# Scratch memset on the Pool queue between the indirect embedding gathers

A Trainium2 kernel in raw Bass, reviewed for correctness before it was run.

## The reference

~~~python
import numpy as np
import jax
import jax.numpy as jnp
def _softmax(x, axis=-1):
    return jax.nn.softmax(x, axis=axis)
def _gelu(x):
    return jax.nn.gelu(x, approximate=True)
def _silu(x):
    return jax.nn.silu(x)
def _sigmoid(x):
    return jax.nn.sigmoid(x)
def _layernorm(x, axis=-1, eps=1e-05):
    m = jnp.mean(x, axis=axis, keepdims=True)
    v = jnp.var(x, axis=axis, keepdims=True)
    return (x - m) / jnp.sqrt(v + eps)
def _scatter_add(tgt, idx, src, axis=0):
    return tgt.at[idx].add(src)
def _segment_sum(src, seg, n):
    return jax.ops.segment_sum(src, seg, n)
kernel_name = 'mk_dlrm_tower_d1_rec_r8_764e8f'
def setup_inputs(seed: int=0):
    np.random.seed(seed)
    _w = jnp.asarray
    def _rec_inputs():
        import jax
        import jax.numpy as jnp
        _tk = jax.random.key(seed)
        ids = jnp.stack([jax.random.randint(jax.random.fold_in(_tk, 200 + f), (2048,), 0, v, jnp.int32) for f, v in enumerate([12500, 12500, 1000, 1000, 12500, 125000, 1000, 12500, 1000, 1000, 12500, 12500, 1000, 12500, 1250, 1000, 12500, 1250, 12500, 1000, 1250, 1250, 1000, 1000, 1000, 1000])], axis=1)
        tbl_0 = 0.05 * jax.random.normal(jax.random.fold_in(_tk, 500 + 0), (12500, 128), jnp.float32)
        tbl_1 = 0.05 * jax.random.normal(jax.random.fold_in(_tk, 500 + 1), (12500, 128), jnp.float32)
        tbl_2 = 0.05 * jax.random.normal(jax.random.fold_in(_tk, 500 + 2), (1000, 128), jnp.float32)
        tbl_3 = 0.05 * jax.random.normal(jax.random.fold_in(_tk, 500 + 3), (1000, 128), jnp.float32)
        tbl_4 = 0.05 * jax.random.normal(jax.random.fold_in(_tk, 500 + 4), (12500, 128), jnp.float32)
        tbl_5 = 0.05 * jax.random.normal(jax.random.fold_in(_tk, 500 + 5), (125000, 128), jnp.float32)
        tbl_6 = 0.05 * jax.random.normal(jax.random.fold_in(_tk, 500 + 6), (1000, 128), jnp.float32)
        tbl_7 = 0.05 * jax.random.normal(jax.random.fold_in(_tk, 500 + 7), (12500, 128), jnp.float32)
        tbl_8 = 0.05 * jax.random.normal(jax.random.fold_in(_tk, 500 + 8), (1000, 128), jnp.float32)
        tbl_9 = 0.05 * jax.random.normal(jax.random.fold_in(_tk, 500 + 9), (1000, 128), jnp.float32)
        tbl_10 = 0.05 * jax.random.normal(jax.random.fold_in(_tk, 500 + 10), (12500, 128), jnp.float32)
        tbl_11 = 0.05 * jax.random.normal(jax.random.fold_in(_tk, 500 + 11), (12500, 128), jnp.float32)
        tbl_12 = 0.05 * jax.random.normal(jax.random.fold_in(_tk, 500 + 12), (1000, 128), jnp.float32)
        tbl_13 = 0.05 * jax.random.normal(jax.random.fold_in(_tk, 500 + 13), (12500, 128), jnp.float32)
        tbl_14 = 0.05 * jax.random.normal(jax.random.fold_in(_tk, 500 + 14), (1250, 128), jnp.float32)
        tbl_15 = 0.05 * jax.random.normal(jax.random.fold_in(_tk, 500 + 15), (1000, 128), jnp.float32)
        tbl_16 = 0.05 * jax.random.normal(jax.random.fold_in(_tk, 500 + 16), (12500, 128), jnp.float32)
        tbl_17 = 0.05 * jax.random.normal(jax.random.fold_in(_tk, 500 + 17), (1250, 128), jnp.float32)
        tbl_18 = 0.05 * jax.random.normal(jax.random.fold_in(_tk, 500 + 18), (12500, 128), jnp.float32)
        tbl_19 = 0.05 * jax.random.normal(jax.random.fold_in(_tk, 500 + 19), (1000, 128), jnp.float32)
        tbl_20 = 0.05 * jax.random.normal(jax.random.fold_in(_tk, 500 + 20), (1250, 128), jnp.float32)
        tbl_21 = 0.05 * jax.random.normal(jax.random.fold_in(_tk, 500 + 21), (1250, 128), jnp.float32)
        tbl_22 = 0.05 * jax.random.normal(jax.random.fold_in(_tk, 500 + 22), (1000, 128), jnp.float32)
        tbl_23 = 0.05 * jax.random.normal(jax.random.fold_in(_tk, 500 + 23), (1000, 128), jnp.float32)
        tbl_24 = 0.05 * jax.random.normal(jax.random.fold_in(_tk, 500 + 24), (1000, 128), jnp.float32)
        tbl_25 = 0.05 * jax.random.normal(jax.random.fold_in(_tk, 500 + 25), (1000, 128), jnp.float32)
        _rk = jax.random.fold_in(_tk, 7)
        r_dense_features = -0.000520686 + 1.00062 * jax.random.normal(jax.random.fold_in(_rk, 101), (2048, 128), jnp.float32)
        W_top1 = 0.0405887 * jax.random.normal(jax.random.fold_in(_tk, 801), (607, 512), jnp.float32)
        W_top2 = 0.0441942 * jax.random.normal(jax.random.fold_in(_tk, 802), (512, 256), jnp.float32)
        W_top3 = 0.0625 * jax.random.normal(jax.random.fold_in(_tk, 803), (256, 1), jnp.float32)
        b_top1 = jnp.zeros((512,), jnp.float32)
        b_top2 = jnp.zeros((256,), jnp.float32)
        return (r_dense_features, ids, tbl_0, tbl_1, tbl_2, tbl_3, tbl_4, tbl_5, tbl_6, tbl_7, tbl_8, tbl_9, tbl_10, tbl_11, tbl_12, tbl_13, tbl_14, tbl_15, tbl_16, tbl_17, tbl_18, tbl_19, tbl_20, tbl_21, tbl_22, tbl_23, tbl_24, tbl_25, W_top1, b_top1, W_top2, b_top2, W_top3)
    r_dense_features, ids, tbl_0, tbl_1, tbl_2, tbl_3, tbl_4, tbl_5, tbl_6, tbl_7, tbl_8, tbl_9, tbl_10, tbl_11, tbl_12, tbl_13, tbl_14, tbl_15, tbl_16, tbl_17, tbl_18, tbl_19, tbl_20, tbl_21, tbl_22, tbl_23, tbl_24, tbl_25, W_top1, b_top1, W_top2, b_top2, W_top3 = _rec_inputs()
    def _L0_rec_setup():
        import jax, jax.numpy as jnp
        import numpy as np
        B, F, D = (2048, 26, 128)
        key = jax.random.key(seed)
        k1, k2 = jax.random.split(key)
        dense_features = jax.random.normal(k1, (B, D), dtype=jnp.float32)
        sparse_features = jax.random.normal(k2, (B, F, D), dtype=jnp.float32)
        return {'dense_features': dense_features, 'sparse_features': sparse_features}
    _L0_rec_all = _L0_rec_setup()
    _L0_rec_in = {k: v for k, v in _L0_rec_all.items() if k in ()}
    del _L0_rec_all
    return {'r_dense_features': r_dense_features, 'ids': ids, 'tbl_0': tbl_0, 'tbl_1': tbl_1, 'tbl_2': tbl_2, 'tbl_3': tbl_3, 'tbl_4': tbl_4, 'tbl_5': tbl_5, 'tbl_6': tbl_6, 'tbl_7': tbl_7, 'tbl_8': tbl_8, 'tbl_9': tbl_9, 'tbl_10': tbl_10, 'tbl_11': tbl_11, 'tbl_12': tbl_12, 'tbl_13': tbl_13, 'tbl_14': tbl_14, 'tbl_15': tbl_15, 'tbl_16': tbl_16, 'tbl_17': tbl_17, 'tbl_18': tbl_18, 'tbl_19': tbl_19, 'tbl_20': tbl_20, 'tbl_21': tbl_21, 'tbl_22': tbl_22, 'tbl_23': tbl_23, 'tbl_24': tbl_24, 'tbl_25': tbl_25, 'W_top1': W_top1, 'b_top1': b_top1, 'W_top2': W_top2, 'b_top2': b_top2, 'W_top3': W_top3}
def reference(r_dense_features, ids, tbl_0, tbl_1, tbl_2, tbl_3, tbl_4, tbl_5, tbl_6, tbl_7, tbl_8, tbl_9, tbl_10, tbl_11, tbl_12, tbl_13, tbl_14, tbl_15, tbl_16, tbl_17, tbl_18, tbl_19, tbl_20, tbl_21, tbl_22, tbl_23, tbl_24, tbl_25, W_top1, b_top1, W_top2, b_top2, W_top3):
    import jax
    import jax.numpy as jnp
    def _L0_rec_ref(dense_features, sparse_features):
        import jax, jax.numpy as jnp
        import numpy as np
        B, F, D = (2048, 26, 128)
        combined = jnp.concatenate([dense_features[:, None, :], sparse_features], axis=1)
        interactions = jnp.einsum('bfd,bgd->bfg', combined, combined)
        iu0, iu1 = np.triu_indices(F + 1, k=1)
        interactions_flat = interactions[:, iu0, iu1]
        return jnp.concatenate([dense_features, interactions_flat], axis=1)
    e = jnp.stack([tbl_0[ids[:, 0]], tbl_1[ids[:, 1]], tbl_2[ids[:, 2]], tbl_3[ids[:, 3]], tbl_4[ids[:, 4]], tbl_5[ids[:, 5]], tbl_6[ids[:, 6]], tbl_7[ids[:, 7]], tbl_8[ids[:, 8]], tbl_9[ids[:, 9]], tbl_10[ids[:, 10]], tbl_11[ids[:, 11]], tbl_12[ids[:, 12]], tbl_13[ids[:, 13]], tbl_14[ids[:, 14]], tbl_15[ids[:, 15]], tbl_16[ids[:, 16]], tbl_17[ids[:, 17]], tbl_18[ids[:, 18]], tbl_19[ids[:, 19]], tbl_20[ids[:, 20]], tbl_21[ids[:, 21]], tbl_22[ids[:, 22]], tbl_23[ids[:, 23]], tbl_24[ids[:, 24]], tbl_25[ids[:, 25]]], axis=1)
    z = _L0_rec_ref(r_dense_features, e)
    z = z.reshape(z.shape[0], -1)
    h = jnp.concatenate([z, r_dense_features], axis=1)
    h = jnp.maximum(h @ W_top1 + b_top1, 0.0)
    h = jnp.maximum(h @ W_top2 + b_top2, 0.0)
    y = h @ W_top3
    return y
_drawn_inputs = setup_inputs
def setup_inputs(seed=0):
    import zlib
    import numpy as np
    out = dict(_drawn_inputs(seed))
    spreads = {'b_top1': (0.0, 0.1), 'b_top2': (0.0, 0.1)}
    factors = {}
    for name, (base, spread) in spreads.items():
        noise = np.random.default_rng([zlib.crc32(name.encode()), seed]).standard_normal(out[name].shape)
        drawn = base * np.exp(spread * noise) if base else spread * noise
        out[name] = jnp.asarray(drawn.astype(out[name].dtype))
    for name, factor in factors.items():
        out[name] = (out[name] * factor).astype(out[name].dtype)
    return out
~~~

## The kernel before

This version passed the check below.

~~~python
from contextlib import ExitStack
import concourse.bass as bass
from concourse import mybir
F32 = mybir.dt.float32
F32R = mybir.dt.float32r
F16 = mybir.dt.float16
I32 = mybir.dt.int32
ALU = mybir.AluOpType
ACT = mybir.ActivationFunctionType
P = 128
HOT = (2, 3, 8, 9, 22, 23, 24, 25)
HOT_TABLE = 1000
HOT_ROWS = 8
HOT_P = HOT_TABLE // HOT_ROWS
NF = 26
FEATS = NF + 1
COLD = tuple(f for f in range(NF) if f not in HOT)
ORDER = (0,) + tuple(f + 1 for f in COLD) + tuple(f + 1 for f in HOT)
STEP = FEATS + 1
PER_STEP = 14
PAIR_ROWS = (FEATS - 1) * PER_STEP
def pair_rows():
    number, n = {}, 0
    for a in range(FEATS):
        for b in range(a + 1, FEATS):
            number[a, b] = n
            n += 1
    out, seen = [], set()
    for g in range(FEATS - 1):
        for k in range(1, PER_STEP + 1):
            i, j = divmod(STEP * g + k, FEATS)
            a, b = sorted((ORDER[i], ORDER[j]))
            if a == b or (a, b) in seen:
                out.append(-1)
            else:
                seen.add((a, b))
                out.append(number[a, b])
    assert len(seen) == n
    return out
def dlrm_tower(nc, dense, ids, hot_ids, tables, w_pairs, w_dense, w_dense2, b1, w2, b2, w3, y):
    B, D = dense.shape
    H1, H2 = w2.shape
    TILES = B // P
    UNITS = TILES // 2
    UNIT = 2 * P
    NH, NC = len(HOT), len(COLD)
    M1, M2 = H1 // P, H2 // P
    LAYERS = M1 + M2 + 1
    HOT_PAIRS = NH // 2
    assert D == P and NH % 2 == 0 and HOT_PAIRS == 4
    COLD_RUNS = [list(range(r, min(r + 4, NC + 1))) for r in range(0, NC + 1, 4)]
    RUNS = len(COLD_RUNS)
    assert RUNS == 5
    ROWS = 32
    GROUP = 4
    CHUNKS = 4
    GROUPS = P // GROUP // CHUNKS
    PITCH = P
    WIDE = GROUP * FEATS
    TALL = ROWS * (GROUP - 1) + FEATS
    PQ = -(-PAIR_ROWS // P)
    K1 = PQ + 1
    LAST_ROWS = PAIR_ROWS - (PQ - 1) * P
    ONEHOTS = 3
    BANKS = 3
    def fills(u):
        even, odd = 2 * u, 2 * u + 1
        out = [("hot", u, 0), ("cold", even, 0), ("cold", even, 1), ("hot", u, 1), ("cold", even, 2),
               ("cold", even, 3), ("hot", u, 2), ("cold", even, 4)]
        if u:
            out.append(("z", odd - 2, 0))
        out += [("hot", u, 3)] + [("cold", odd, r) for r in range(RUNS)]
        return out + [("z", even, 0)]
    FILLS = [fill for u in range(UNITS) for fill in fills(u)] + [("z", TILES - 1, 0)]
    NUMBER = {fill: n for n, fill in enumerate(FILLS)}
    def turned_up_to(kind, t, r):
        return sum(fill[0] != "hot" for fill in FILLS[:NUMBER[kind, t, r] + 1])
    with ExitStack() as ctx:
        def sb(name, shape, dt=F32):
            return ctx.enter_context(nc.sbuf_tensor(name, shape, dt))
        def ps(name, shape, dt=F32):
            return ctx.enter_context(nc.psum_tensor(name, shape, dt))
        def sem(name):
            return ctx.enter_context(nc.semaphore(name))
        idx = sb("idx", [P, TILES, NF], I32)
        hot_idx = sb("hot_idx", [HOT_P, NH, UNIT], I32)
        ident = sb("ident", [P, P])
        row_of = sb("row_of", [HOT_P, HOT_ROWS], I32)
        emb = sb("emb", [P, 2, NC + 1, D])
        xT = sb("xT", [P, 2, P, ROWS])
        with nc.sbuf_tensor("stage", [HOT_P, NH, HOT_ROWS * D], F32) as stage:
            pass
        hot_low = sb("hot_low", [HOT_P, NH, HOT_ROWS * D], F32R)
        hot_high = sb("hot_high", [HOT_P, NH, HOT_ROWS * D], F32R)
        with nc.sbuf_tensor("ones", [P, P], F32) as ones:
            pass
        onehot = [sb(f"onehot{i}", [HOT_P, HOT_ROWS, UNIT], F32R) for i in range(ONEHOTS)]
        zg = [sb(f"zg{a}", [P, FEATS, ROWS]) for a in range(2)]
        zf = sb("zf", [P, ROWS * FEATS])
        zc = sb("zc", [P, PQ * P])
        z_high = sb("z_high", [P, K1, UNIT], F32R)
        z_low = sb("z_low", [P, K1, UNIT], F32R)
        with nc.sbuf_tensor("wz", [P, K1, H1], F32) as wz:
            pass
        wz_low = sb("wz_low", [P, K1, H1], F32R)
        wz_high = sb("wz_high", [P, K1, H1], F32R)
        with nc.sbuf_tensor("w2s", [P, M1, H2], F32) as w2s:
            pass
        w2_low = sb("w2_low", [P, M1, H2], F32R)
        w2_high = sb("w2_high", [P, M1, H2], F32R)
        w3s = sb("w3s", [P, M2])
        b1s = sb("b1s", [P, M1])
        b2s = sb("b2s", [P, M2])
        with nc.sbuf_tensor("wd2", [P, H1], F32) as wd2:
            pass
        h1_high = sb("h1_high", [P, M1, UNIT], F32R)
        h1_low = sb("h1_low", [P, M1, UNIT], F32R)
        h1 = sb("h1", [P, 2, UNIT])
        h2 = sb("h2", [P, M2, UNIT])
        y_sb = sb("y_sb", [P, TILES])
        t_ps = [ps(f"t_ps{i}", [P, 4, P]) for i in range(BANKS)]
        g_ps = [ps(f"g_ps{i}", [P, GROUPS, PITCH]) for i in range(2)]
        h_ps = ps("h_ps", [P, 512])
        idx_landed = sem("idx_landed")
        hot_idx_landed = [sem(f"hot_idx_landed{a}") for a in range(2)]
        dense_landed = [sem(f"dense_landed{a}") for a in range(2)]
        gathered = [[sem(f"gathered{a}_{r}") for r in range(RUNS)] for a in range(2)]
        table_landed = [sem(f"table_landed{h}") for h in range(NH)]
        w1_landed = sem("w1_landed")
        small_landed = sem("small_landed")
        ones_set = sem("ones_set")
        ident_ready = sem("ident_ready")
        rows_numbered = sem("rows_numbered")
        pads_zero = sem("pads_zero")
        zg_zero = sem("zg_zero")
        wd_summed = sem("wd_summed")
        weights_high = sem("weights_high")
        weights_cut = sem("weights_cut")
        table_high = sem("table_high")
        table_cut = sem("table_cut")
        onehot_ready = sem("onehot_ready")
        looked_up = sem("looked_up")
        turned = sem("turned")
        emptied = sem("emptied")
        gram_done = sem("gram_done")
        out_act = sem("out_act")
        out_dve = sem("out_dve")
        z_turned = sem("z_turned")
        z_packed = sem("z_packed")
        z_cut = sem("z_cut")
        dense_high = sem("dense_high")
        dense_cut = sem("dense_cut")
        h_done = sem("h_done")
        h_ready = sem("h_ready")
        h_cut = sem("h_cut")
        y_done = sem("y_done")
        y_copied = sem("y_copied")
        y_stored = sem("y_stored")
        block = ctx.enter_context(nc.Block())
        dense_tiles = dense.rearrange("(p t) d -> p t d", t=TILES)
        def weight_chunk(i):
            if i < K1:
                rows = LAST_ROWS if i == PQ - 1 else P
                return wz_high[0:rows, i, :], wz_low[0:rows, i, :], wz[0:rows, i, :]
            return w2_high[:, i - K1, :], w2_low[:, i - K1, :], w2s[:, i - K1, :]
        def z_fills(n):
            return sum(fill[0] == "z" for fill in FILLS[:n + 1])
        def gram_out(t, j, c):
            own = g_ps[c % 2][ROWS * j:ROWS * j + FEATS, :, FEATS * j:FEATS * (j + 1)]
            to = zg[t % 2][ROWS * j:ROWS * j + FEATS, :, GROUPS * c:GROUPS * (c + 1)]
            return to, own.rearrange("r n g -> r g n")
        ACT_PARTS = (0, 1, 2)
        DVE_PARTS = (3,)
        @block.sync
        def _(sp):
            sp.dma_start(idx[:], ids.rearrange("(p t) f -> p t f", t=TILES)).then_inc(idx_landed, 16)
            def load_hot_idx(u, a):
                four = hot_ids[4 * a:4 * (a + 1), UNIT * u:UNIT * (u + 1)]
                sp.dma_start(hot_idx[:, 4 * a:4 * (a + 1), :], four.unsqueeze(0).to_broadcast([HOT_P, 4, UNIT])
                             ).then_inc(hot_idx_landed[a], 16)
            def load_dense(t):
                sp.dma_start(emb[:, t % 2, 0, :], dense_tiles[:, t, :]).then_inc(dense_landed[t % 2], 16)
            load_hot_idx(0, 0)
            load_hot_idx(0, 1)
            for h, f in enumerate(HOT):
                sp.dma_start(stage[:, h, :], tables[f].rearrange("(p k) d -> p (k d)", k=HOT_ROWS)
                             ).then_inc(table_landed[h], 16)
                if h == 1:
                    load_dense(0)
                    load_dense(1)
            sp.dma_start(wz[:, 0:PQ - 1, :], w_pairs[0:(PQ - 1) * P, :].rearrange("(q p) n -> p q n", p=P)
                         ).then_inc(w1_landed, 16)
            sp.dma_start(wz[0:LAST_ROWS, PQ - 1, :], w_pairs[(PQ - 1) * P:PAIR_ROWS, :]).then_inc(w1_landed, 16)
            sp.dma_start(wz[:, PQ, :], w_dense).then_inc(w1_landed, 16)
            sp.dma_start(wd2[:], w_dense2).then_inc(w1_landed, 16)
            sp.dma_start(w2s[:], w2.rearrange("(m p) n -> p m n", p=P)).then_inc(small_landed, 16)
            with nc.allow_non_contiguous_dma(reason="a few hundred words, once"):
                sp.dma_start(b1s[:], b1.rearrange("(m p) -> p m", p=P)).then_inc(small_landed, 16)
                sp.dma_start(b2s[:], b2.rearrange("(m p) -> p m", p=P)).then_inc(small_landed, 16)
                sp.dma_start(w3s[:], w3.rearrange("(m p) o -> p (m o)", p=P)).then_inc(small_landed, 16)
            for t in range(2, TILES):
                sp.wait_ge(turned, turned_up_to("cold", t - 2, 0))
                load_dense(t)
                if t % 2 == 0:
                    for a in range(2):
                        sp.wait_ge(onehot_ready, NH * (t // 2 - 1) + 4 * (a + 1))
                        load_hot_idx(t // 2, a)
            sp.wait_ge(y_copied, UNITS)
            y_rows = y.rearrange("(n j t) o -> j n (t o)", j=GROUP, t=TILES)
            for j in range(GROUP):
                sp.dma_start(y_rows[j], y_sb[ROWS * j:ROWS * (j + 1), :]).then_inc(y_stored, 16)
            sp.wait_ge(y_stored, 16 * GROUP)
        @block.gpsimd
        def _(pool):
            pool.memset(ones[:], 1.0).then_inc(ones_set, 1)
            pool.wait_ge(ones_set, 1)
            pool.affine_select(out=ident[:], in_=ones[:], compare_op=ALU.is_equal, fill=0.0, base=0,
                               pattern=[[-1, P]], channel_multiplier=1).then_inc(ident_ready, 1)
            pool.iota(row_of[:], [[1, HOT_ROWS]], base=0, channel_multiplier=HOT_ROWS).then_inc(rows_numbered, 1)
            pool.wait_ge(idx_landed, 16)
            for t in range(TILES):
                for r in range(RUNS):
                    if t >= 2:
                        pool.wait_ge(turned, turned_up_to("cold", t - 2, r))
                    for place in COLD_RUNS[r]:
                        if place:
                            f = COLD[place - 1]
                            pool.indirect_dma_start(
                                emb[:, t % 2, place, :], None, tables[f][:, :],
                                bass.IndirectOffsetOnAxis(ap=idx[:, t, f:f + 1], axis=0)
                            ).then_inc(gathered[t % 2][r], 16)
        @block.tensor
        def _(pe):
            def begin(fill):
                n = NUMBER[fill]
                if n >= BANKS:
                    pe.wait_ge(emptied, n - BANKS + 1)
                    if FILLS[n - BANKS][0] == "z":
                        pe.wait_ge(z_cut, z_fills(n - BANKS))
                return t_ps[n % BANKS]
            def look_up(u, h):
                c = h // 2
                bank = begin(("hot", u, c)) if h % 2 == 0 else t_ps[NUMBER["hot", u, c] % BANKS]
                if u == 0:
                    pe.wait_ge(table_cut, h + 1)
                pe.wait_ge(onehot_ready, NH * u + h + 1)
                out = bank[:, 2 * (h % 2):2 * (h % 2) + 2, :].rearrange("d a s -> d (a s)")
                for part in (hot_low, hot_high):
                    for k in range(HOT_ROWS):
                        last = pe.matmul(out, part[:, h, P * k:P * (k + 1)], onehot[(NH * u + h) % ONEHOTS][:, k, :],
                                         start=(part is hot_low and k == 0),
                                         stop=(part is hot_high and k == HOT_ROWS - 1))
                last.then_inc(looked_up, 1)
            def turn(t, r):
                bank = begin(("cold", t, r))
                if r == 0:
                    pe.wait_ge(dense_landed[t % 2], 16 * (t // 2 + 1))
                pe.wait_ge(gathered[t % 2][r], 16 * (len(COLD_RUNS[r]) - (r == 0)) * (t // 2 + 1))
                for n, place in enumerate(COLD_RUNS[r]):
                    last = pe.transpose(bank[:, n, :], emb[:, t % 2, place, :], ident[:])
                last.then_inc(turned, 1)
            def gram(t, c):
                n = CHUNKS * t + c
                if c == 0:
                    pe.wait_ge(emptied, max(NUMBER["cold", t, RUNS - 1], NUMBER["hot", t // 2, HOT_PAIRS - 1]) + 1)
                    if t == 0:
                        pe.wait_ge(pads_zero, 1)
                if n >= 2:
                    pe.wait_ge(out_act, n - 1)
                    pe.wait_ge(out_dve, n - 1)
                for i in range(GROUPS):
                    s0 = GROUP * (GROUPS * c + i)
                    four = xT[:, t % 2, s0:s0 + GROUP, :]
                    last = pe.matmul(g_ps[c % 2][0:TALL, i, 0:WIDE], four.rearrange("d s f -> d (s f)")[:, 0:TALL],
                                     four[:, :, 0:FEATS], start=True, stop=True)
                last.then_inc(gram_done, 1)
            def turn_z(t):
                bank = begin(("z", t, 0))
                pe.wait_ge(z_packed, t + 1)
                for q in range(PQ):
                    last = pe.transpose(bank[:, q, :], zc[:, P * q:P * (q + 1)], ident[:])
                last.then_inc(turned, 1)
            def in_parts(out, w_high, w_low, x_high, x_low, start, stop):
                pe.matmul(out, w_low, x_high, start=start, stop=False)
                pe.matmul(out, w_high, x_low, start=False, stop=False)
                return pe.matmul(out, w_high, x_high, start=False, stop=stop)
            def layer(u, i):
                out = h_ps[:, 0:UNIT]
                if i == 0:
                    pe.wait_ge(z_cut, 2 * u + 2)
                    pe.wait_ge(dense_cut, u + 1)
                    if u == 0:
                        pe.wait_ge(weights_cut, K1 + M1)
                        pe.wait_ge(small_landed, 64)
                    else:
                        pe.wait_ge(y_copied, u)
                else:
                    pe.wait_ge(h_ready, (LAYERS - 1) * u + i)
                if i < M1:
                    cols = slice(P * i, P * (i + 1))
                    for q in range(K1):
                        rows = LAST_ROWS if q == PQ - 1 else P
                        last = in_parts(out, wz_high[0:rows, q, cols], wz_low[0:rows, q, cols],
                                        z_high[0:rows, q, :], z_low[0:rows, q, :], q == 0, q == K1 - 1)
                    last.then_inc(h_done, 1)
                elif i < M1 + M2:
                    cols = slice(P * (i - M1), P * (i - M1 + 1))
                    pe.wait_ge(h_cut, M1 * (u + 1))
                    for k in range(M1):
                        last = in_parts(out, w2_high[:, k, cols], w2_low[:, k, cols], h1_high[:, k, :],
                                        h1_low[:, k, :], k == 0, k == M1 - 1)
                    last.then_inc(h_done, 1)
                else:
                    for tile in range(2):
                        for c in range(M2):
                            last = pe.matmul(h_ps[:, tile:tile + 1], h2[:, c, P * tile:P * (tile + 1)],
                                             w3s[:, c:c + 1], start=(c == 0), stop=(c == M2 - 1))
                    last.then_inc(y_done, 1)
            pe.wait_ge(ident_ready, 1)
            for u in range(UNITS):
                even, odd = 2 * u, 2 * u + 1
                look_up(u, 0)
                look_up(u, 1)
                turn(even, 0)
                turn(even, 1)
                look_up(u, 2)
                look_up(u, 3)
                turn(even, 2)
                turn(even, 3)
                look_up(u, 4)
                look_up(u, 5)
                turn(even, 4)
                if u:
                    turn_z(even - 1)
                look_up(u, 6)
                look_up(u, 7)
                turn(odd, 0)
                turn(odd, 1)
                for c in range(CHUNKS):
                    gram(even, c)
                    if u:
                        layer(u - 1, c)
                    if c < 3:
                        turn(odd, 2 + c)
                gram(odd, 0)
                gram(odd, 1)
                if u:
                    layer(u - 1, 4)
                gram(odd, 2)
                turn_z(even)
                if u:
                    layer(u - 1, 5)
                gram(odd, 3)
                if u:
                    layer(u - 1, 6)
            turn_z(TILES - 1)
            for i in range(LAYERS):
                layer(UNITS - 1, i)
        @block.vector
        def _(dve):
            def one_hot(u, h):
                if h % 4 == 0:
                    dve.wait_ge(hot_idx_landed[h // 4], 16 * (u + 1))
                n = NH * u + h
                if n >= ONEHOTS:
                    dve.wait_ge(looked_up, n - ONEHOTS + 1)
                here = hot_idx[:, h, :].unsqueeze(1).to_broadcast([HOT_P, HOT_ROWS, UNIT])
                rows = row_of[:].unsqueeze(2).to_broadcast([HOT_P, HOT_ROWS, UNIT])
                dve.tensor_tensor(onehot[n % ONEHOTS][:], here, rows, ALU.is_equal).then_inc(onehot_ready, 1)
            def cut_table(h):
                dve.wait_ge(table_high, h + 1)
                dve.tensor_tensor(hot_low[:, h, :], stage[:, h, :], hot_high[:, h, :].bitcast(F32),
                                  ALU.subtract).then_inc(table_cut, 1)
            def cut_weights(i):
                high, low, whole = weight_chunk(i)
                dve.wait_ge(weights_high, i + 1)
                dve.tensor_tensor(low, whole, high.bitcast(F32), ALU.subtract).then_inc(weights_cut, 1)
            def copy_gram(t, c):
                if t == 0 and c == 0:
                    dve.wait_ge(zg_zero, 1)
                dve.wait_ge(gram_done, CHUNKS * t + c + 1)
                for j in DVE_PARTS:
                    last = dve.tensor_copy(*gram_out(t, j, c))
                last.then_inc(out_dve, 1)
            def pack(t):
                dve.wait_ge(out_act, CHUNKS * (t + 1))
                dve.wait_ge(out_dve, CHUNKS * (t + 1))
                dve.transpose(zf[:].rearrange("p (f g) -> p g f", g=FEATS), zg[t % 2][:]).then_inc(z_turned, 1)
                dve.wait_ge(z_turned, t + 1)
                if t:
                    dve.wait_ge(turned, turned_up_to("z", t - 1, 0))
                dve.tensor_copy(zc[:, 0:PAIR_ROWS].rearrange("p (g k) -> p g k", k=PER_STEP),
                                zf[:, 0:STEP * (FEATS - 1)].rearrange("p (g c) -> p g c", c=STEP)[:, :, 1:PER_STEP + 1]
                                ).then_inc(z_packed, 1)
            def cut_z(t):
                half = slice(P * (t % 2), P * (t % 2 + 1))
                bank = t_ps[NUMBER["z", t, 0] % BANKS]
                dve.wait_ge(emptied, NUMBER["z", t, 0] + 1)
                dve.tensor_tensor(z_low[:, 0:PQ, half], bank[:, 0:PQ, :], z_high[:, 0:PQ, half].bitcast(F32),
                                  ALU.subtract).then_inc(z_cut, 1)
            def cut_dense(u):
                dve.wait_ge(dense_high, u + 1)
                dve.tensor_tensor(z_low[:, PQ, :].rearrange("d (a j n) -> d a j n", a=2, j=GROUP),
                                  xT[:, :, :, 0].rearrange("d a (n j) -> d a j n", j=GROUP),
                                  z_high[:, PQ, :].bitcast(F32).rearrange("d (a j n) -> d a j n", a=2, j=GROUP),
                                  ALU.subtract).then_inc(dense_cut, 1)
            def cut_h(u, i):
                dve.wait_ge(h_ready, (LAYERS - 1) * u + i + 1)
                dve.tensor_tensor(h1_low[:, i, :], h1[:, i % 2, :], h1_high[:, i, :].bitcast(F32),
                                  ALU.subtract).then_inc(h_cut, 1)
            dve.wait_ge(rows_numbered, 1)
            one_hot(0, 0)
            dve.memset(zc[:, PAIR_ROWS:], 0.0)
            for a in range(2):
                last = dve.memset(xT[:, a, :, FEATS:ROWS], 0.0)
            last.then_inc(pads_zero, 1)
            for a in range(2):
                last = dve.memset(zg[a][:], 0.0)
            last.then_inc(zg_zero, 1)
            cut_table(0)
            for h in range(1, 3):
                one_hot(0, h)
                cut_table(h)
            cut_table(3)
            for u in range(UNITS):
                even, odd = 2 * u, 2 * u + 1
                if u:
                    pack(even - 1)
                one_hot(u, 3)
                if u == 0:
                    cut_table(4)
                one_hot(u, 4)
                if u == 0:
                    cut_table(5)
                one_hot(u, 5)
                if u == 0:
                    cut_table(6)
                one_hot(u, 6)
                if u == 0:
                    cut_table(7)
                one_hot(u, 7)
                if u:
                    cut_z(even - 1)
                if u + 1 < UNITS:
                    one_hot(u + 1, 0)
                copy_gram(even, 0)
                if u:
                    cut_h(u - 1, 0)
                copy_gram(even, 1)
                if u + 1 < UNITS:
                    one_hot(u + 1, 1)
                if u:
                    cut_h(u - 1, 1)
                copy_gram(even, 2)
                if u:
                    cut_h(u - 1, 2)
                copy_gram(even, 3)
                if u:
                    cut_h(u - 1, 3)
                pack(even)
                cut_dense(u)
                copy_gram(odd, 0)
                copy_gram(odd, 1)
                if u + 1 < UNITS:
                    one_hot(u + 1, 2)
                copy_gram(odd, 2)
                cut_z(even)
                copy_gram(odd, 3)
                if u == 0:
                    dve.wait_ge(w1_landed, 64)
                    dve.tensor_tensor(wz[:, PQ, :], wz[:, PQ, :], wd2[:], ALU.add).then_inc(wd_summed, 1)
                    for i in range(K1 + M1):
                        cut_weights(i)
            pack(TILES - 1)
            cut_z(TILES - 1)
            for i in range(M1):
                cut_h(UNITS - 1, i)
        @block.scalar
        def _(act):
            def table_part(h):
                act.wait_ge(table_landed[h], 16)
                act.copy(hot_high[:, h, :], stage[:, h, :]).then_inc(table_high, 1)
            def weight_part(i):
                high, _, whole = weight_chunk(i)
                act.copy(high, whole).then_inc(weights_high, 1)
            def copy_hot(u, c):
                bank = t_ps[NUMBER["hot", u, c] % BANKS]
                if c == 0 and u:
                    act.wait_ge(gram_done, CHUNKS * 2 * u)
                act.wait_ge(looked_up, NH * u + 2 * c + 2)
                place = NC + 1 + 2 * c
                act.copy(xT[:, :, :, place:place + 2],
                         bank[:].rearrange("d (h a) s -> d a s h", a=2)).then_inc(emptied, 1)
            def copy_cold(t, r):
                bank = t_ps[NUMBER["cold", t, r] % BANKS]
                places = COLD_RUNS[r]
                act.wait_ge(turned, turned_up_to("cold", t, r))
                if r == 0 and t >= 2:
                    act.wait_ge(gram_done, CHUNKS * (t - 1))
                    act.wait_ge(dense_cut, t // 2)
                act.copy(xT[:, t % 2, :, places[0]:places[-1] + 1],
                         bank[:, 0:len(places), :].rearrange("d f s -> d s f")).then_inc(emptied, 1)
            def copy_gram(t, c):
                if c == 0 and t >= 2:
                    act.wait_ge(z_turned, t - 1)
                if c == 0 and t == 0:
                    act.wait_ge(zg_zero, 1)
                act.wait_ge(gram_done, CHUNKS * t + c + 1)
                for j in ACT_PARTS:
                    last = act.copy(*gram_out(t, j, c))
                last.then_inc(out_act, 1)
            def copy_z(t):
                bank = t_ps[NUMBER["z", t, 0] % BANKS]
                half = slice(P * (t % 2), P * (t % 2 + 1))
                act.wait_ge(turned, turned_up_to("z", t, 0))
                if t >= 2 and t % 2 == 0:
                    act.wait_ge(h_done, (LAYERS - 1) * (t // 2 - 1) + M1)
                act.copy(z_high[:, 0:PQ, half], bank[:, 0:PQ, :]).then_inc(emptied, 1)
            def copy_dense(u):
                act.wait_ge(emptied, NUMBER["cold", 2 * u + 1, 0] + 1)
                if u:
                    act.wait_ge(h_done, (LAYERS - 1) * (u - 1) + M1)
                act.copy(z_high[:, PQ, :].rearrange("d (a j n) -> d a j n", a=2, j=GROUP),
                         xT[:, :, :, 0].rearrange("d a (n j) -> d a j n", j=GROUP)).then_inc(dense_high, 1)
            def layer(u, i):
                if i < M1:
                    act.wait_ge(h_done, (LAYERS - 1) * u + i + 1)
                    if i >= 2 or u:
                        act.wait_ge(h_cut, M1 * u + i - 1)
                    act.activation(h1_high[:, i, :], h_ps[:, 0:UNIT], ACT.Relu, bias=b1s[:, i:i + 1])
                    act.activation(h1[:, i % 2, :], h_ps[:, 0:UNIT], ACT.Relu,
                                   bias=b1s[:, i:i + 1]).then_inc(h_ready, 1)
                elif i < M1 + M2:
                    act.wait_ge(h_done, (LAYERS - 1) * u + i + 1)
                    act.activation(h2[:, i - M1, :], h_ps[:, 0:UNIT], ACT.Relu,
                                   bias=b2s[:, i - M1:i - M1 + 1]).then_inc(h_ready, 1)
                else:
                    act.wait_ge(y_done, u + 1)
                    act.copy(y_sb[:, 2 * u:2 * u + 2], h_ps[:, 0:2]).then_inc(y_copied, 1)
            for h in range(4):
                table_part(h)
            for u in range(UNITS):
                even, odd = 2 * u, 2 * u + 1
                copy_hot(u, 0)
                if u == 0:
                    table_part(4)
                copy_cold(even, 0)
                copy_cold(even, 1)
                if u == 0:
                    table_part(5)
                copy_hot(u, 1)
                copy_cold(even, 2)
                copy_cold(even, 3)
                if u == 0:
                    table_part(6)
                    table_part(7)
                copy_hot(u, 2)
                copy_cold(even, 4)
                if u:
                    copy_z(even - 1)
                copy_hot(u, 3)
                copy_cold(odd, 0)
                copy_cold(odd, 1)
                if u == 1:
                    act.wait_ge(small_landed, 64)
                for c in range(CHUNKS):
                    copy_gram(even, c)
                    if u:
                        layer(u - 1, c)
                    if c < 3:
                        copy_cold(odd, 2 + c)
                copy_dense(u)
                copy_gram(odd, 0)
                copy_gram(odd, 1)
                if u:
                    layer(u - 1, 4)
                copy_gram(odd, 2)
                copy_z(even)
                if u:
                    layer(u - 1, 5)
                copy_gram(odd, 3)
                if u:
                    layer(u - 1, 6)
                else:
                    act.wait_ge(wd_summed, 1)
                    act.wait_ge(w1_landed, 64)
                    act.wait_ge(small_landed, 64)
                    for i in range(K1 + M1):
                        weight_part(i)
            copy_z(TILES - 1)
            for i in range(LAYERS):
                layer(UNITS - 1, i)
def kernel(**inputs):
    import numpy as _np
    import concourse.bacc as _bacc
    from concourse import mybir as _mybir
    from concourse.bass_utils import run_bass_kernel_spmd as _run
    nc = _bacc.Bacc("TRN2", target_bir_lowering=False, num_devices=1)
    laid = {name: _np.asarray(value) for name, value in inputs.items()}
    w1 = laid.pop("W_top1")
    ids = laid["ids"]
    B = ids.shape[0]
    D = laid["r_dense_features"].shape[1]
    laid["hot_ids"] = ids.reshape(P, B // P, -1)[:, :, list(HOT)].transpose(2, 1, 0).reshape(len(HOT), B)
    rows = pair_rows()
    pairs = _np.concatenate([w1[D:w1.shape[0] - D], _np.zeros_like(w1[0:1])])
    laid["W_pairs"] = pairs[_np.array(rows)]
    laid["W_dense"] = w1[0:D]
    laid["W_dense2"] = w1[w1.shape[0] - D:]
    arrays, aps = {}, {}
    for name, value in laid.items():
        a = _np.ascontiguousarray(value)
        arrays[f"in_{name}"] = a
        aps[name] = nc.dram_tensor(f"in_{name}", a.shape, _mybir.dt.from_np(a.dtype), kind="ExternalInput").ap()
    y = nc.dram_tensor("out_y", (B, 1), _mybir.dt.float32, kind="ExternalOutput").ap()
    dlrm_tower(nc, aps["r_dense_features"], aps["ids"], aps["hot_ids"], [aps[f"tbl_{f}"] for f in range(NF)],
               aps["W_pairs"], aps["W_dense"], aps["W_dense2"], aps["b_top1"], aps["W_top2"], aps["b_top2"],
               aps["W_top3"], y)
    r = _run(nc, [arrays], core_ids=[0])
    return r.results[0]["out_y"]
~~~

## The change

The Pool engine issues 18 indirect gathers per tile, back to back, for the cold embedding tables. The change puts a small piece of Pool work after each gather, a zero fill of a private [128, 128] fp32 scratch tile, so that descriptor generation is spread out in time. Nothing reads the scratch tile, and the data path, the semaphores and the order of the gathers stay as they were.

~~~diff
--- before.py
+++ after.py
@@ -82,8 +82,9 @@
             return ctx.enter_context(nc.psum_tensor(name, shape, dt))
         def sem(name):
             return ctx.enter_context(nc.semaphore(name))
         idx = sb("idx", [P, TILES, NF], I32)
+        breath = sb("breath", [P, P])
         hot_idx = sb("hot_idx", [HOT_P, NH, UNIT], I32)
         ident = sb("ident", [P, P])
         row_of = sb("row_of", [HOT_P, HOT_ROWS], I32)
         emb = sb("emb", [P, 2, NC + 1, D])
@@ -228,8 +229,9 @@
                             pool.indirect_dma_start(
                                 emb[:, t % 2, place, :], None, tables[f][:, :],
                                 bass.IndirectOffsetOnAxis(ap=idx[:, t, f:f + 1], axis=0)
                             ).then_inc(gathered[t % 2][r], 16)
+                            pool.memset(breath[:], 0.0)
         @block.tensor
         def _(pe):
             def begin(fill):
                 n = NUMBER[fill]
~~~

## The check

The check is the build for the chip, then a run in the instruction-level simulator with its race detector on. The run must end, and the outputs must be finite and agree with the reference within bounds. The ways it can end:

A. it passes
B. a data race: two accesses to the same memory (SBUF, PSUM or DRAM) that nothing orders, a PSUM bank conflict among them
C. a semaphore race: a wait that different increments can meet, or an increment or clear that is not ordered with a wait and can change what the wait sees
D. deadlock or hang: instructions wait on each other for ever, whether the build finds the cycle, the simulator stops, or the run times out
E. NaN or inf turns up in an output or on the way
F. wrong values: finite, but they differ from the reference by more than the check allows
G. a read of memory that was never written or still holds another tile's data, or an access out of bounds
H. the build refuses the kernel: no space, an operand or instruction that the hardware rules do not allow, or a check of the builder such as low-precision accumulation
I. the chip stops the program with an error

## The review, before the run

**What changed.** There is one new SBUF tensor, `breath = sb("breath", [P, P])`, and one new instruction, `pool.memset(breath[:], 0.0)`, after every `indirect_dma_start`. It runs for 16 tiles with 18 cold places each, so 288 times.

**Space.** Bytes per partition:
- `idx` 1664, `breath` 512, `hot_idx` 8192, `ident` 512, `row_of` 32.
- `emb` 19456, `xT` 32768, `hot_low` and `hot_high` 65536, one-hots 24576.
- `zg` 6912, `zf` 3456, `zc` 1536, `z_high` and `z_low` 8192.
- `wz` parts 16384, `w2` parts 8192, `h1` parts 8192, `h1` and `h2` 4096, small tiles about 100.

The sum is about 210,300. The Trainium skill's SBUF page gives about 208 KiB usable, which is 212,992. It fits with roughly 2.6 KB to spare.

**Aliases.** `stage`/`hot_low`, `ones`/`onehot0`, `wz`/`wz_low`, `w2s`/`w2_low` and `wd2`/`h1_high` rely on a freed tensor being reused by the next one. `breath` is entered earlier and stays allocated, so it moves each pair by the same 512 bytes. Element alignment is kept, and `breath` overlaps nothing.

**Counts.** The memset carries no `then_inc`. `gathered[t % 2][r]` still receives 16 per gather, and PE still waits for `16 * (len(COLD_RUNS[r]) - (r == 0)) * (t // 2 + 1)`. That is 48 for run 0, 64 for runs 1 to 3 and 48 for run 4, per use. No wait or increment moved.

**Deadlock.** The memset waits on nothing. The Pool section still waits only on `ones_set`, `idx_landed` and `turned`. Sharing an SBUF port pair with VectorE costs time but adds no cycle of waits.

**Legality.** An fp32 SBUF memset on Pool is the same form as `pool.memset(ones[:], 1.0)`, which passed.

**Values and uninitialised reads.** Nothing reads `breath`, so it can reach neither `y` nor a NaN check.

**Ordering of the scratch tile.** This place deserves the least trust. All 288 memsets write the same 64 KiB. No semaphore is raised by one and waited for by the next.

Within one run the Pool stream is gather, memset, gather, memset, with no wait at all. Run 1 of tile 0 alone has four such writes. For t < 2 no `turned` wait is executed, so 36 writes follow each other freely.

Later waits on `turned` do not help either. They follow the gather's DMA semaphore through PE, and the memset comes after that gather in the stream. The last memset of a run is therefore not covered.

On silicon this is probably harmless. The skill's GPSIMD page says each core serves its own 16 partitions and takes its next share after finishing the last, so the same core rewrites the same bytes with the same zeros.

The detector may still judge by completion before start. The surrounding code suggests so, because it waits on its own engine repeatedly:
- Pool waits `ones_set` before `affine_select`.
- DVE waits `z_turned` before reading `zf`.
- DVE waits `out_dve` inside `pack`.
- DVE waits `zg_zero` before `copy_gram` overwrites its own memset of `zg`. That last pair is write after write on one engine, the shape introduced here.

Elsewhere outside PE, a second write by the same engine to the same bytes is ordered through a reader. `onehot` goes through `looked_up`, `h1` through `h_cut`, and `zf` through `z_packed`, PE and `gram_done`. The new memset is the first rewrite with no such chain.

The doubt that remains is whether the detector exempts in-order writes by one engine. The passing version leans on in-order completion (`ones` against `onehot0` through `rows_numbered`), but that does not show that a later write counts as starting after an earlier one finished.

**Chances.** A 40, B 54, C 1, D 1, E 0, F 1, G 1, H 2, I 0.

Forecast: B.

## The result

The version failed with a data race.

~~~text
RaceCondition: Single-core race (core 0)
WRITE(breath) without proper synchronization with prior op WRITE(breath) which is Pool instruction #10, but this WRITE is only synchronized with Pool instructions through #5.
Prior Instruction I-145 :  PL Memset out=[dt.float32@breath_set:[[128, 128], [1, 128]]] mode=Const constant=0 
Current Instruction I-149 :  PL Memset out=[dt.float32@breath_set:[[128, 128], [1, 128]]] mode=Const constant=0 
~~~

## The repair

A later version passed the same check. Against the failing version:

~~~diff
--- before.py
+++ after.py
@@ -129,6 +129,7 @@
         table_landed = [sem(f"table_landed{h}") for h in range(NH)]
         w1_landed = sem("w1_landed")
         small_landed = sem("small_landed")
+        breathed = sem("breathed")
         ones_set = sem("ones_set")
         ident_ready = sem("ident_ready")
         rows_numbered = sem("rows_numbered")
@@ -219,6 +220,7 @@
                                pattern=[[-1, P]], channel_multiplier=1).then_inc(ident_ready, 1)
             pool.iota(row_of[:], [[1, HOT_ROWS]], base=0, channel_multiplier=HOT_ROWS).then_inc(rows_numbered, 1)
             pool.wait_ge(idx_landed, 16)
+            breaths = 0
             for t in range(TILES):
                 for r in range(RUNS):
                     if t >= 2:
@@ -230,7 +232,10 @@
                                 emb[:, t % 2, place, :], None, tables[f][:, :],
                                 bass.IndirectOffsetOnAxis(ap=idx[:, t, f:f + 1], axis=0)
                             ).then_inc(gathered[t % 2][r], 16)
-                            pool.memset(breath[:], 0.0)
+                            if breaths:
+                                pool.wait_ge(breathed, breaths)
+                            pool.memset(breath[:], 0.0).then_inc(breathed, 1)
+                            breaths += 1
         @block.tensor
         def _(pe):
             def begin(fill):
~~~

## Which parts matter

Each of these was run through the same check:

- only the part of the repair at lines 132 to 132 (from `ones_set = sem("ones_set")`) of the failing version: failed with a data race, as before
- only the part of the repair at lines 222 to 222 (from `for t in range(TILES):`) of the failing version: failed with a data race, as before
- the repair without its part at lines 233 to 233 (from `pool.memset(breath[:], 0.0)`) of the failing version: failed with a data race, as before

## Why

The fault is one line, `pool.memset(breath[:], 0.0)`, placed inside the gather loop after every `indirect_dma_start`. It writes the same [128, 128] tile on each of its 288 trips: 16 tiles times 18 cold places. It raises no semaphore, and no wait stands between one memset and the next within a run.

The order in tile 0, run 0 shows it. The Pool queue issues the gather for place 1, a memset, the gather for place 2, and a memset. Between the two memsets there is only a gather, whose `then_inc(gathered[t % 2][r], 16)` is waited for by PE and not by Pool. So nothing tells Pool that the first write of `breath` has completed before the second starts.

The tool says this directly. The prior operation is `WRITE(breath)`, "which is Pool instruction #10, but this WRITE is only synchronized with Pool instructions through #5". Both quoted instructions are the constant-0 memset over the whole tile. The detector thus gives no credit for program order between these two Pool writes. It asks for a wait, before the later write, on a semaphore that shows the earlier one complete.

The other waits in the loop do not supply it. For t below 2, `pool.wait_ge(turned, ...)` is not executed at all. From t = 2 it follows a chain through PE from the gathers of tile t - 2, so it says nothing about the memsets of tile t - 1 or of tile t. The memset after the last gather of a run lies behind that gather in the queue, and it raises nothing that PE could see.

The repair has three parts:
- `breathed = sem("breathed")` creates a semaphore.
- `breaths = 0` starts a Python counter.
- The third part puts `if breaths: pool.wait_ge(breathed, breaths)` before the memset and `.then_inc(breathed, 1)` on it, then counts up.

The third part removes the fault. Memset number n, counted from 0, waits for `breathed` to reach n, and exactly n earlier memsets have each added 1. No other instruction raises `breathed`, so the wait can be met only when every earlier memset has completed. The last wait is for 287, and 288 increments are made in all. Since each wait is met by instructions already ahead of it in the same queue, it cannot block for ever.

The part runs agree. The semaphore alone still races, the counter alone still races, and both together without the third part still race. The first two parts are only names that the third part uses. By the code, the third part cannot be built without them; that was not run.

The repair is a real ordering and does not merely quieten the checker: each write now begins after the one before it has finished. It does not change any result, because nothing reads `breath`.

Some things are not settled. The wait and the increment of the third part were not tried apart. The numbers #10 and #5 are not tied here to particular trips. Separate scratch tiles in place of a semaphore were not run either. Dropping the memset and the tile gives back the version before the change, which passed.

## On a chip

Most likely only the checker objects. By the Trainium skill's GPSIMD page, each Pool core serves its own 16 partitions and takes up the next instruction once its own share is done, so one core would write the same zeros over the same bytes, and the code has no reader of `breath`. No chip run is shown.

## The review in hindsight

The review named the fault and the letter. The deciding step was to follow the new tile and not the data path: "All 288 memsets write the same 64 KiB. No semaphore is raised by one and waited for by the next." It then closed the tempting way out, the `turned` waits, by noting that they are absent for t < 2 and that the last memset of a run comes after the gather they trace back to.

The open question was whether the detector excuses in-order writes by one engine. The review looked for evidence in the passing code and found the closest match: DVE waits `zg_zero` before it overwrites its own memset of `zg`. That is a write after a write on one engine, guarded by a semaphore, and the tool's message confirms the reading.

The space count, at about 210,300 of about 212,800 bytes, is consistent with the repaired version, which keeps the same tile and passes.

## What to carry to other kernels

When an instruction is added to a loop outside PE, look at the bytes it writes even if nothing reads them: check that a second write of the same bytes by the same engine comes after a wait or an explicit drain that shows the first complete, because for these Pool writes the detector did not accept program order. A semaphore that is declared but neither raised nor waited for changes nothing. Check also that a wait already in the loop does not trace back only to an instruction ahead of the new one in the queue.
